# A change to a kernel

A Trainium2 kernel in raw Bass. Each change is traced through the code before it is run; then its result is given, and at the end why.

## The inputs

From the reference program:

~~~python
kernel_name = 'mk_vit_tower_cls_d1_tok_img1024_r4_1d1ebd'
~~~

The reference program's inputs, by name, type and shape:

~~~text
x: float32 [32, 256, 256, 1]
cls_tok: float32 [1, 1, 256]
L0_tok_Wa: float32 [1024, 1]
L0_tok_ba: float32 [1]
L0_tok_Wd1: float32 [3072, 3]
L0_tok_bd1: float32 [3]
L0_tok_Wd2: float32 [12288, 3]
L0_tok_bd2: float32 [3]
L0_tok_Wd3: float32 [49152, 3]
L0_tok_bd3: float32 [3]
L0_attn_w_qkv: float32 [256, 16, 192]
L0_attn_b_qkv: float32 [16, 192]
L0_attn_w_out: float32 [16, 64, 256]
L0_attn_b_out: float32 [256]
L0_ffn_w_gate: float32 [1024, 256]
L0_ffn_w_up: float32 [1024, 256]
L0_ffn_w_down: float32 [256, 1024]
~~~

## The kernel

This version passes the check below. Parts that the changes do not touch are left out, as marked.

~~~python
from contextlib import ExitStack
import concourse.bass as bass
from concourse import mybir
ALU = mybir.AluOpType
ACT = mybir.ActivationFunctionType
AX = mybir.AxisListType
F32 = mybir.dt.float32
F16 = mybir.dt.float16
P = 128
IMAGES, SIDE = 32, 256
HEADS, DH = 16, 64
INNER = 1024
T = SIDE // P
KC = SIDE // P
PAIRS = HEADS // 2
CLS = P
KW = SIDE + 1
W0 = P + 1
SCOLS = W0 + KW
WSCALE = 64.0
MAGIC = 1.5 * 2.0 ** 23
# ... lines 22 to 44 stand in the diff
    def settle(self):
        self.eng.wait_ge(self.sem, self.base + self.n)
    def link(self, ins):
        self.mark(ins)
        self.settle()
def pt_use(h, start):
# ... lines 51 to 53 left out
def vit_layer(nc, x, cls_tok, Wa, ba, Wd1, bd1, Wd2, bd2, Wd3, bd3, w_qkv, b_qkv, w_out, b_out,
              w_gate, w_up, w_down, c_cos, c_sin, c_rel, c_mask, c_row, c_avg, c_eye, out):
    with ExitStack() as ctx:
# ... lines 57 to 62 left out
        bias = sb("bias", [P, HEADS, 2 * W0])
        avg = sb("avg", [P, 3, P])
        eye = sb("eye", [P, P])
        eye16 = sb("eye16", [P, P], F16)
        ones = sb("ones", [P, P])
# ... lines 68 to 73 left out
        wgu = sb("wgu", [P, KC, 2 * INNER], F16)
# ... lines 75 to 79 left out
        g1 = sb("g1", [P, 3, T * 2 * 128])
        g2 = sb("g2", [P, 3, T * 2 * 64])
        g3 = sb("g3", [P, 4, T * 2 * 32])
        gbias = sb("gbias", [P, 10])
        fac = sb("fac", [P, 9])
        negh = sb("negh", [P, 1])
        magic = sb("magic", [P, 1])
        wsc = sb("wsc", [P, 16])
        xin = sb("xin", [P, T, SIDE])
        d1 = sb("d1", [P, T, 2, 128])
        d2 = sb("d2", [P, T, 2, 64])
        d3 = sb("d3", [P, T, 2, 32])
        part = sb("part", [P, 10])
        vtmp = sb("vtmp", [P, 768])
        zz = sb("zz", [P, 10])
# ... lines 95 to 103 left out
        ve = sb("ve", [P, T])
        rstd = sb("rstd", [P, T])
        xn = sb("xn", [P, T, SIDE])
        dots = u0[:, :, :].rearrange("p t n -> p (t n)")
# ... lines 108 to 124 left out
        ve2 = sb("ve2", [P, T])
        rstd2 = sb("rstd2", [P, T])
        xq = sb("xq", [P, T, SIDE], F16)
        xqt = sb("xqt", [P, KC, SIDE], F16)
        es = sb("es", [P, 24])
        th = sb("th", [P, 2, 512])
        xn2 = th[:, 0, :].rearrange("p (t n) -> p t n", t=T)
        q2 = sb("q2", [P, INNER], F16)
# ... lines 133 to 147 left out
        gu = carve(INNER)
# ... lines 149 to 168 left out
        psum = [ctx.enter_context(nc.psum_tensor(f"bank{i}", [P, 512], F32)) for i in range(8)]
        s_bank, pt_bank, o_bank, b_bank, g_bank, u_bank = psum[0:2], psum[2:4], psum[4], psum[5], psum[6], psum[7]
# ... lines 171 to 177 left out
        x_in, d_ready, sum_ready = sem("x_in"), sem("d_ready"), sem("sum_ready")
        z_ready, ez_ready, u_ready, syn_ready = sem("z_ready"), sem("ez_ready"), sem("u_ready"), sem("syn_ready")
        var_ready, rstd_ready, h_ready, hr_ready = sem("var_ready"), sem("rstd_ready"), sem("h_ready"), sem("hr_ready")
        hr_moved, xn_ready, chain_a = sem("hr_moved"), sem("xn_ready"), sem("chain_a")
        xt_ready, xth_done, xtl_done = sem("xt_ready"), sem("xth_done"), sem("xtl_done")
        qk_ready, rq_ready, t1_done, t2_ready, qk_done = sem("qk_ready"), sem("rq_ready"), sem("t1_done"), sem("t2_ready"), sem("qk_done")
        rot_done = [sem("rot_done0"), sem("rot_done1")]
        v_ready, vf_ready, vh_done, vl_done = sem("v_ready"), sem("vf_ready"), sem("vh_done"), sem("vl_done")
        s_ready, t_done, e_done, pt_ready = sem("s_ready"), sem("t_done"), sem("e_done"), sem("pt_ready")
        hi_done, pt_free, pv_done, ao_ready, rinv_ready = sem("hi_done"), sem("pt_free"), sem("pv_done"), sem("ao_ready"), sem("rinv_ready")
        op_ready, h2_done, var2_ready, rstd2_ready = sem("op_ready"), sem("h2_done"), sem("var2_ready"), sem("rstd2_ready")
        xq_ready, xqt_ready, xqt_done, coeffs = sem("xq_ready"), sem("xqt_ready"), sem("xqt_done"), sem("coeffs")
        g_ready, up_ready, th_done, gate_done, gu_done = sem("g_ready"), sem("up_ready"), sem("th_done"), sem("gate_done"), sem("gu_done")
        s2_ready, round_done, q2_ready, q2t_ready, q2t_done = sem("s2_ready"), sem("round_done"), sem("q2_ready"), sem("q2t_ready"), sem("q2t_done")
# ... lines 192 to 201 left out
            step(31, 1)
            step(32, 0)
            step(33, 1)
        def stages(s):
            if not isinstance(s, int):
                return True, True, True, True
# ... lines 208 to 213 stand in the diff
            return isinstance(i, int) and i == 0
        def rope_parts(par, g):
            if g < 4:
                return [(qt[par][:, 2 * g:2 * g + 2, :], slice(0, SIDE))]
            j = slice(2 * g - 8, 2 * g - 6)
            return [(kt[par][:, j, 0:P], slice(0, P)), (kt[par][:, j, P + 1:KW], slice(P, SIDE))]
        def weight_parts(wqk, wv, k):
            n = HEADS * DH
            for dst, q in ((wqk[:, k, 0:n], 0), (wqk[:, k, n:2 * n], 1), (wv[:, k, :], 2)):
                yield dst.rearrange("p (h d) -> p h d", h=HEADS), q
        block = ctx.enter_context(nc.Block())
        @block.sync
        def _(sp):
# ... lines 227 to 230 left out
            sp.dma_start(clsb, cls_tok[0, 0:1, :].broadcast_to([P, SIDE])).then_inc(const_in, 16)
            sp.dma_start(bo_row, b_out.unsqueeze(0)).then_inc(const_in, 16)
            for k, b in enumerate((bd1, bd2, bd3)):
                sp.dma_start(gbias[:, 3 * k:3 * k + 3], b.unsqueeze(0).broadcast_to([P, 3])).then_inc(const_in, 16)
            sp.dma_start(gbias[:, 9:10], ba.unsqueeze(0).broadcast_to([P, 1])).then_inc(const_in, 16)
# ... lines 236 to 249 left out
            sp.dma_start(rawd.rearrange("p (m n) -> p m n", n=INNER), w_down.rearrange("(m p) n -> p m n", p=P)).then_inc(ff_in, 16)
# ... lines 251 to 256 left out
            def rotate(b, g):
                sp.wait_ge(rq_ready, 8 * b + g + 1)
                fence(sp)
                if g >= 2 or not isinstance(b, int) or b > 0:
                    sp.wait_ge(qk_done, 8 * b + g - 1)
# ... lines 262 to 265 left out
            def step(s, par):
                has_a, has_b, has_c, has_e = stages(s)
                for k in range(SLOTS):
                    if k == 0 and has_c:
# ... lines 270 to 274 left out
                        sp.dma_start(hr2[:, 1 - par, :], hr[:, 1 - par, :]).then_inc(hr_moved, 16)
                    if k == 1 and (not isinstance(s, int) or s + 2 < IMAGES):
                        sp.wait_ge(d_ready, s + 2)
# ... lines 278 to 294 left out
        def _(pool):
            pool.memset(ones[:, :], 1.0).then_inc(fill_done, 1)
            pool.memset(negh[:, :], -0.5).then_inc(fill_done, 1)
            pool.memset(magic[:, :], MAGIC).then_inc(fill_done, 1)
            for l in range(3):
                pool.memset(fac[:, 3 * l:3 * l + 3], (0.125, 0.25, 0.5)[l]).then_inc(fill_done, 1)
            pool.memset(g3[:, 3, :], 0.0).then_inc(fill_done, 1)
            pool.wait_ge(fill_done, 2)
            pool.wait_ge(cls_var, 1)
            pool.tensor_tensor(rstd[:, 0:1], ve[:, 0:1], negh[:, :], ALU.pow).then_inc(cls_rstd, 1)
            pool.wait_ge(prep_done, 1)
            def coefficients(a):
                pool.wait_ge(x_in, 16 * (a + 1))
                if not isinstance(a, int) or a > 0:
                    pool.wait_ge(u_ready, a)
                pool.tensor_tensor(d1[:, :, 0, :], xin[:, :, 0::2], xin[:, :, 1::2], ALU.add).then_inc(coeffs, 1)
                pool.tensor_tensor(d1[:, :, 1, :], xin[:, :, 0::2], xin[:, :, 1::2], ALU.subtract).then_inc(coeffs, 1)
                pool.wait_ge(coeffs, 4 * a + 2)
                pool.tensor_tensor(d2[:, :, 0, :], d1[:, :, 0, 0::2], d1[:, :, 0, 1::2], ALU.add).then_inc(coeffs, 1)
                pool.tensor_tensor(d2[:, :, 1, :], d1[:, :, 0, 0::2], d1[:, :, 0, 1::2], ALU.subtract).then_inc(coeffs, 1)
                pool.wait_ge(coeffs, 4 * a + 4)
                pool.tensor_tensor(d3[:, :, 0, :], d2[:, :, 0, 0::2], d2[:, :, 0, 1::2], ALU.add)
                pool.tensor_tensor(d3[:, :, 1, :], d2[:, :, 0, 0::2], d2[:, :, 0, 1::2], ALU.subtract).then_inc(d_ready, 1)
# ... lines 318 to 323 stand in the diff
                        g = QK_SLOT.index(k - 1)
                        pool.wait_ge(rot_done[g % 2], 256 * s + 64 * (g // 2 + 1))
                        r = rot[:, g % 2]
                        pool.tensor_tensor(r, r, sin[:, :].unsqueeze(1).broadcast_to([P, 2, SIDE]), ALU.mult).then_inc(t2_ready, 1)
                        pool.wait_ge(t1_done, 8 * s + g + 1)
                        pool.wait_ge(t2_ready, 8 * s + g + 1)
                        for dst, cols in rope_parts(par, g):
                            ins = pool.tensor_tensor(dst, dst, rot[:, g % 2, :, cols], ALU.add)
                        ins.then_inc(qk_done, 1)
                    if has_b and k in V_SLOT:
                        v = V_SLOT.index(k)
                        t, n = v // 2, v % 2
# ... lines 336 to 347 stand in the diff
                        obb = ob[:, :].unsqueeze(1).broadcast_to([P, T, SIDE])
                        pool.wait_ge(h_ready, s + 2)
                        pool.tensor_tensor(hr[:, 1 - par, :].rearrange("p (t n) -> p t n", t=T), hh[:, :, :], obb, ALU.add).then_inc(hr_ready, 1)
            coefficients(0)
            each_step(pool, step)
        @block.scalar
        def _(act):
            def identity(dst, src, **kw):
                return act.activation(dst, src, ACT.Identity, **kw)
            def exps(c, h):
                r = tp[:, h % 4]
                for t in range(T):
                    act.wait_ge(t_done, 32 * c + 2 * h + t + 1)
                    cols = r[:, 0:W0] if t == 0 else r[:, W0:SCOLS]
                    act.activation(cols, cols, ACT.Exp, bias=nm[:, t, h:h + 1], scale=-1.0,
                                   accum_out=rs[:, t, h:h + 1]).then_inc(e_done, 1)
# ... lines 364 to 372 left out
                if not first(c):
                    act.wait_ge(op_ready, c)
                hi_of(c, at_use(g, last), at_h[:, :, 2 * g:2 * g + 2, :],
                      pt_bank[at_use(g, last) % 2][:, :].rearrange("p (t j n) -> p t j n", t=T, j=2))
            def step(s, par):
                has_a, has_b, has_c, has_e = stages(s)
# ... lines 379 to 386 stand in the diff
                        act.activation(q2t[:, :, :].rearrange("p j n -> p (j n)"), g_bank[:, :].bitcast(F16), ACT.Copy).then_inc(q2t_done, 1)
# ... lines 388 to 393 stand in the diff
                    if has_b and k in QK_SLOT:
                        g = QK_SLOT.index(k)
                        act.wait_ge(qk_ready, 8 * s + g + 1)
                        if g >= 2 or not isinstance(s, int) or s > 0:
                            act.wait_ge(t1_done, 8 * s + g - 1)
                            act.wait_ge(rot_done[g % 2], 256 * s + 64 * (g // 2))
                        q_scale = 1.0 / WSCALE / (3 * DH) ** 0.5 if g < 4 else 1.0 / WSCALE
                        identity(rq[:, g % 2, 0], b_bank[:, 0:SIDE], bias=bqk[:, 2 * g:2 * g + 1], scale=q_scale)
                        ins = identity(rq[:, g % 2, 1], b_bank[:, SIDE:512], bias=bqk[:, 2 * g + 1:2 * g + 2], scale=q_scale)
                        ins.then_inc(rq_ready, 1)
                    if has_a and k == SUM_SLOT + 1:
                        act.wait_ge(z_ready, s + 2)
                        act.activation(ez[:, :], zz[:, :], ACT.Exp).then_inc(ez_ready, 1)
                    if has_c:
                        pt_hi(c, k, start)
                    if k == 2 and has_e and not start:
# ... lines 410 to 427 stand in the diff
                        if n >= 2 or not start:
                            act.wait_ge(gu_done, 4 * e + n - 1)
                        act.activation(th[:, n % 2], g_bank[:, :], ACT.Tanh, scale=es[:, 6 + n // 2:7 + n // 2]).then_inc(th_done, 1)
            act.preload_act_table(ACT.Exp)
            act.wait_ge(wq_in, 16 * 9)
            for k in range(KC):
                for dst, q in weight_parts(wqk_h, wv_h, k):
                    act.activation(dst, raw[:, k, :, q * DH:(q + 1) * DH], ACT.Copy, scale=WSCALE).then_inc(w_hi, 1)
            act.activation(wo_h[:, :, :], rawo, ACT.Copy, scale=WSCALE).then_inc(w_hi, 1)
            for u in range(6):
                act.wait_ge(turned, u + 1)
                src = psum[u % 2][:, :].bitcast(F16)
                if u < 4:
                    ins = act.activation(wgu[:, u % 2, (u // 2) * INNER:(u // 2 + 1) * INNER], src, ACT.Copy)
# ... lines 442 to 447 left out
        def _(pe):
# ... lines 449 to 455 left out
            for lvl, (w, n) in enumerate(((rd3, 128), (rd2, 64), (rd1, 32))):
                plus, minus = row[2 * lvl], row[2 * lvl + 1]
                for t in range(T):
                    rows = slice(t * P, (t + 1) * P)
                    for lohi in range(2):
# ... lines 461 to 463 left out
                        bank = psum[u % 8][:, 0:3 * n]
# ... lines 465 to 480 left out
            pe.matmul(psum[1][:, 0:3], ones[:, :], wsc[:, 0:3], start=True, stop=True).then_inc(cls_turned, 1)
# ... lines 482 to 496 left out
            pe.matmul(psum[6][:, 0:SIDE], ones[0:1, :], bo_row, start=False, stop=True).then_inc(ob_ready, 1)
            pe.wait_ge(mean_ready, 1)
            for w in range(3):
                pe.wait_ge(tern_ready, w + 1)
                for k in range(2):
# ... lines 502 to 504 left out
                    bank = psum[u % 2][:, :].bitcast(F16)
# ... lines 506 to 515 left out
            def scores(c, h, par, start):
                half = slice(64 * (h % 2), 64 * (h % 2) + 64)
                if not start or h >= 2:
                    pe.wait_ge(t_done, 32 * c + 2 * h - 2)
                j = h // 2
                bank = s_bank[h % 2]
                pe.matmul(bank[:, 0:W0], qt[par][half, j, 0:P], kt[par][half, j, 0:W0], start=True, stop=True)
                pe.matmul(bank[:, W0:SCOLS], qt[par][half, j, P:SIDE], kt[par][half, j, :], start=True, stop=True).then_inc(s_ready, 1)
# ... lines 524 to 542 left out
            def values(c, h, par, start):
# ... lines 544 to 548 left out
                feat = slice(h * DH, (h + 1) * DH)
                for t in range(T):
                    dst = o_bank[:, t * SIDE + (h % 4) * DH:t * SIDE + (h % 4 + 1) * DH]
                    blocks = [(0, 0)] if t == 0 else [(1, 0), (2, 1)]
                    for n, (pb, kb) in enumerate(blocks):
                        ins = split3(dst, (ptr_h[:, h % 2, pb, :], ptr_l[:, h % 2, pb, :]),
                                     (vh[par][:, kb, feat], vl[par][:, kb, feat]), n == 0, n == len(blocks) - 1)
                ins.then_inc(pv_done, 1)
            def step(s, par):
                has_a, has_b, has_c, has_e = stages(s)
                start = isinstance(s, int) and s == 1
                a, c, e, cp = s + 1, s - 1, s - 1, 1 - par
                for k in range(SLOTS):
# ... lines 562 to 576 stand in the diff
                        pe.wait_ge(xq_ready, e + 1)
                        for kc in range(KC):
                            for t in range(T):
# ... lines 580 to 592 stand in the diff
                            pe.wait_ge(vf_ready, 4 * s)
                        for kc in range(KC):
                            for t in range(T):
                                ins = pe.transpose(b_bank[:, kc * SIDE + t * P:kc * SIDE + (t + 1) * P], xn[:, t, kc * P:(kc + 1) * P], eye[:, :])
                        ins.then_inc(xt_ready, 1)
                    if has_b and k in QK_SLOT:
                        g = QK_SLOT.index(k)
                        if g == 0:
                            pe.wait_ge(xtl_done, s + 1)
                        else:
                            pe.wait_ge(rq_ready, 8 * s + g)
                        for i in range(2):
                            chunk = slice((2 * g + i) * P, (2 * g + i + 1) * P)
                            for kc in range(KC):
                                ins = split3(b_bank[:, i * SIDE:(i + 1) * SIDE], (wqk_h[:, kc, chunk], wqk_l[:, kc, chunk]),
                                             (xt_h[:, kc, :], xt_l[:, kc, :]), kc == 0, kc == KC - 1)
                        ins.then_inc(qk_ready, 1)
                    if has_b and k in V_SLOT:
                        v = V_SLOT.index(k)
                        if v == 0 and has_a:
                            pe.wait_ge(h_ready, a + 1)
                        elif v == 0:
                            pe.wait_ge(rq_ready, 8 * s + 8)
                        elif v == 2 and has_e:
                            pe.wait_ge(out_ready, 2 * e + 1)
                        else:
                            pe.wait_ge(vf_ready, 4 * s + v)
                        t, cols = v // 2, slice((v % 2) * 512, (v % 2 + 1) * 512)
                        for kc in range(KC):
                            ins = split3(b_bank[:, :], (xt_h[:, kc, t * P:(t + 1) * P], xt_l[:, kc, t * P:(t + 1) * P]),
                                         (wv_h[:, kc, cols], wv_l[:, kc, cols]), kc == 0, kc == KC - 1)
                        ins.then_inc(v_ready, 1)
                    if has_a and k == SYN_SLOT:
                        if has_b:
                            pe.wait_ge(rq_ready, 8 * s + 8)
                        pe.wait_ge(u_ready, a + 1)
                        pe.matmul(b_bank[:, :], avg[:, 0, :], u1[:, :, :].rearrange("p t n -> p (t n)"), start=True, stop=False)
                        pe.matmul(b_bank[:, :], avg[:, 1, :], u2[:, :, :].rearrange("p t n -> p (t n)").unsqueeze(2).broadcast_to([P, T * 128, 2]), start=False, stop=False)
                        pe.matmul(b_bank[:, :], avg[:, 2, :], u3[:, :, :].rearrange("p t n -> p (t n)").unsqueeze(2).broadcast_to([P, T * 64, 4]), start=False, stop=True).then_inc(syn_ready, 1)
                    if has_c:
                        transposes(c, k, start)
                    if k == 2 and has_e and not start:
                        out_transposes(c - 1, 3, not has_c)
                    if has_c and k >= 6 and k % 4 == 2:
                        out_transposes(c, k // 4 - 1)
                    if has_e and k in OP_SLOT and not start:
                        t = OP_SLOT.index(k)
                        if t == 0:
                            pe.wait_ge(q2t_done, 2 * e)
                            pe.wait_ge(pt_free, 20 * (e - 1) + at_use(3, not has_c) + 1)
                        for j in range(PAIRS):
                            ins = split3(g_bank[:, t * SIDE:(t + 1) * SIDE], (at_h[:, t, j, :], at_l[:, t, j, :]),
# ... lines 645 to 663 stand in the diff
                            pe.wait_ge(gu_done, 4 * e + 4)
                        else:
                            pe.wait_ge(vf_ready, 4 * s + 2 if has_b else 4 * IMAGES)
                        pe.wait_ge(q2t_done, 2 * e + t + 1)
                        for j in range(INNER // P):
                            ins = pe.matmul((b_bank, u_bank)[t][:, 0:SIDE], q2t[:, j, :], wdn[:, j, :], start=j == 0, stop=j == INNER // P - 1)
                        ins.then_inc(down_ready, 1)
                    if has_c and k >= 1:
# ... lines 672 to 677 stand in the diff
            ts, tt, stt = dve.tensor_scalar, dve.tensor_tensor, dve.scalar_tensor_tensor
            prep_chain = Chain(dve, prep, 0)
            link, mark = prep_chain.link, prep_chain.mark
            dve.wait_ge(const_in, 16 * 15)
            link(dve.bn_stats(st[:, 0, :], clsb))
            link(dve.bn_aggr(mv[:, 0, :], st[:, 0, :]))
            ts(ve[:, 0:1], mv[:, 0, 1:2], 1e-5, None, ALU.add).then_inc(cls_var, 1)
            mark(dve.tensor_copy(eye16[:, :], eye[:, :]))
            for h in range(HEADS):
                slope = 2.0 ** (-0.5 * (h + 1)) * 8.0
                mark(stt(bias[:, h, :], rel, slope, mask, ALU.mult, ALU.add))
            dve.wait_ge(cls_rstd, 1)
            ts(xn2[:, 0, :], clsb, mv[:, 0, 0:1], rstd[:, 0:1], ALU.subtract, ALU.mult).then_inc(cls_normed, 1)
            for u in range(14):
                dve.wait_ge(spread_ready, u + 1)
                lvl, t, lohi = (u // 4, u // 2 % 2, u % 2) if u < 12 else (3, u - 12, 0)
                if lvl < 3:
                    n = 128 >> lvl
                    dst = (g1, g2, g3)[lvl][:, 0:3, :].rearrange("p o (t l c) -> p o t l c", t=T, l=2)[:, :, t, lohi, :]
# ... lines 697 to 703 left out
            for k, w in enumerate((rawg, rawu, rawd)):
                dve.tensor_reduce(wsc[:, k:k + 1], w, AX.X, ALU.add, apply_absolute_value=True).then_inc(abs_ready, 1)
            dve.wait_ge(cls_turned, 1)
            dve.tensor_copy(rot[:, 0, 0, :], psum[0][:, 0:KC * P]).then_inc(xct_ready, 1)
# ... lines 708 to 728 left out
            tt(vcls, psum[5][:, 0:PAIRS], bv[:, :], ALU.add).then_inc(vcls_ready, 1)
            link(ts(bqk[:, 0:PAIRS], bqk[:, 0:PAIRS], (3 * DH) ** -0.5, None, ALU.mult))
            for k, w in enumerate((rawg, rawu, rawd)):
# ... lines 732 to 735 left out
                ts(tern, w, -MAGIC, None, ALU.add).then_inc(tern_ready, 1)
# ... lines 737 to 743 left out
            dve.tensor_copy(gs[:, 40:41], magic[:, :]).then_inc(prep_done, 1)
            dve.wait_ge(prep_done, 1)
            ca, ce = Chain(dve, chain_a, CHAIN_A), Chain(dve, chain_e, CHAIN_E)
            def ttr(c, h, start):
                dve.wait_ge(s_ready, 16 * c + h + 1)
                if not start or h >= 4:
                    dve.wait_ge(pt_ready, 20 * c + pt_use(h - 4, start) + 1 if h >= 4 else 20 * c - 20 + pt_use(h + 12, False) + 1)
                fence(dve)
                r, bank = tp[:, h % 4], s_bank[h % 2]
                for t in range(T):
                    cols = slice(0, W0) if t == 0 else slice(W0, SCOLS)
                    b = bias[:, h, W0:2 * W0] if t == 0 else bias[:, h, 0:KW]
                    dve.tensor_tensor_reduce(r[:, cols], bank[:, cols], b, -1.0, 3.0e38, ALU.add, ALU.min,
                                             nm[:, t, h:h + 1]).then_inc(t_done, 1)
            def lo_of(c, use, dst, src, hi):
                dve.wait_ge(hi_done, 20 * c + use + 1)
                tt(dst, src, hi, ALU.subtract).then_inc(pt_free, 1)
# ... lines 761 to 763 left out
            def at_lo(c, g, last=False):
                feat = slice(2 * g, 2 * g + 2)
                lo_of(c, at_use(g, last), at_l[:, :, feat, :], pt_bank[at_use(g, last) % 2][:, :].rearrange("p (t j n) -> p t j n", t=T, j=2), at_h[:, :, feat, :])
            def normalise(c, g):
                dve.wait_ge(e_done, 32 * c + 8 * g + 8)
                dve.reciprocal(rinv[:, :, :], rs[:, :, 4 * g:4 * g + 4]).then_inc(rinv_ready, 1)
                dve.wait_ge(rinv_ready, 4 * c + g + 1)
                dve.wait_ge(pv_done, 16 * c + 4 * g + 4)
                if not first(c) or g >= 2:
# ... lines 773 to 781 stand in the diff
                           gs[:, 0:3].unsqueeze(2).broadcast_to([P, 3, 3]), ALU.subtract))
                ts(zz[:, 9:10], zz[:, 9:10], -1.0, None, ALU.mult).then_inc(z_ready, 1)
            def gate_scalars(a):
                dve.wait_ge(ez_ready, a + 1)
                ca.mark(dve.tensor_reduce(gs[:, 4:7], ez[:, 0:9].rearrange("p (l o) -> p l o", l=3), AX.X, ALU.add))
                ca.link(ts(gs[:, 7:8], ez[:, 9:10], 1.0, None, ALU.add))
                ca.link(dve.reciprocal(gs[:, 8:12], gs[:, 4:8]))
                fw = gs[:, 12:21]
                ca.link(tt(fw.rearrange("p (l o) -> p l o", l=3), ez[:, 0:9].rearrange("p (l o) -> p l o", l=3),
                           gs[:, 8:11].unsqueeze(2).broadcast_to([P, 3, 3]), ALU.mult))
                ca.link(tt(fw, fw, fac[:, :], ALU.mult))
                ca.mark(ts(gs[:, 21:24], gs[:, 14:21:3], -1.0, None, ALU.mult))
                ca.mark(tt(gs[:, 24:27], gs[:, 13:21:3], gs[:, 14:21:3], ALU.subtract))
                ca.mark(tt(gs[:, 27:30], gs[:, 14:21:3], gs[:, 13:21:3], ALU.subtract))
                ca.link(stt(gs[:, 30:31], gs[:, 11:12], 0.125, gs[:, 12:13], ALU.mult, ALU.subtract))
# ... lines 797 to 815 left out
            def combine_high(a):
# ... lines 817 to 824 left out
                stt(u1[:, :, 1::2], hi1, sc(29), w1, ALU.mult, ALU.add).then_inc(u_ready, 1)
            def norm_stats(chain, src, stats, agg, shifted, ready, index):
# ... lines 827 to 833 left out
                ts(shifted[:, :], agg[:, :, 1], 1e-5, None, ALU.add).then_inc(ready, 1)
            def quantise_tokens(e, ep):
                dve.wait_ge(rstd2_ready, e + 1)
# ... lines 837 to 839 left out
                ce.link(dve.tensor_reduce(es[:, 0:2], xn2[:, :, :], AX.X, ALU.max, apply_absolute_value=True))
                ce.link(ts(es[:, 0:2], es[:, 0:2], 1e-5, None, ALU.max))
                ce.link(dve.reciprocal(es[:, 2:4], es[:, 0:2]))
                ce.mark(ts(es[:, 4:6], es[:, 2:4], 127.0, None, ALU.mult))
                ce.mark(ts(es[:, 6:8], es[:, 0:2], wsc[:, 9:10], None, ALU.mult))
                ce.link(ts(es[:, 8:10], es[:, 0:2], wsc[:, 10:11], None, ALU.mult))
                ce.mark(tt(es[:, 10:12], es[:, 6:8], es[:, 8:10], ALU.mult))
            def round_tokens(e):
                ce.settle()
                for t in range(T):
                    ce.mark(ts(xn2[:, t, :], xn2[:, t, :], es[:, 4 + t:5 + t], MAGIC, ALU.mult, ALU.add))
                ce.settle()
                ts(xq[:, :, :], xn2[:, :, :], -MAGIC, None, ALU.add).then_inc(xq_ready, 1)
            def inner_scale(e, t):
                f = es[:, 10 + t:11 + t]
                ce.link(dve.tensor_reduce(es[:, 12 + t:13 + t], gu, AX.X, ALU.max, apply_absolute_value=True))
                ce.link(ts(es[:, 12 + t:13 + t], es[:, 12 + t:13 + t], f, 1e-5, ALU.mult, ALU.max))
                ce.link(dve.reciprocal(es[:, 14 + t:15 + t], es[:, 12 + t:13 + t]))
                ce.mark(ts(es[:, 20 + t:21 + t], es[:, 12 + t:13 + t], wsc[:, 11:12], None, ALU.mult))
                ts(es[:, 18 + t:19 + t], es[:, 14 + t:15 + t], f, 127.0, ALU.mult, ALU.mult).then_inc(s2_ready, 1)
            def step(s, par):
# ... lines 861 to 873 stand in the diff
                        stt(h2[:, ep, t, :], (b_bank, u_bank)[t][:, 0:SIDE], es[:, 20 + t:21 + t], h2[:, ep, t, :], ALU.mult, ALU.add).then_inc(out_ready, 1)
                        dve.wait_ge(out_ready, 2 * e + t + 1)
                        assert t == 0 or ce.n == CHAIN_E, ce.n
                    if has_e and not start and k == 1:
                        normalise(c - 1, 3)
                    if has_c and k >= 5 and k % 4 == 1:
                        normalise(c, k // 4 - 1)
                    if has_b and k == XT_SLOT:
                        dve.wait_ge(xth_done, s + 1)
                        tt(xt_l[:, :, :], b_bank[:, :].rearrange("p (k n) -> p k n", k=KC), xt_h[:, :, :], ALU.subtract).then_inc(xtl_done, 1)
                    if has_b and k in QK_SLOT:
                        g = QK_SLOT.index(k)
                        dve.wait_ge(rq_ready, 8 * s + g + 1)
                        for n, (dst, r) in enumerate(rope_parts(par, g)):
                            ins = tt(dst, rq[:, g % 2, :, r], cos[:, r].unsqueeze(1).broadcast_to([P, 2, r.stop - r.start]), ALU.mult)
                        ins.then_inc(t1_done, 1)
                    if has_b and k in V_SLOT:
                        v = V_SLOT.index(k)
                        t, cols = v // 2, slice((v % 2) * 512, (v % 2 + 1) * 512)
                        dve.wait_ge(v_ready, 4 * s + v + 1)
# ... lines 894 to 909 stand in the diff
                        gate_scalars(a)
                    if has_a and k == SUM_SLOT + 2:
                        combine_low(a)
                    if has_a and k == SUM_SLOT + 3:
                        combine_high(a)
                    if has_a and k == SYN_SLOT:
# ... lines 916 to 918 left out
                        tt(hh[:, :, :], b_bank[:, :].rearrange("p (t n) -> p t n", t=T), u0[:, :, :], ALU.add).then_inc(h_ready, 1)
                        dve.wait_ge(h_ready, a + 1)
                        norm_stats(ca, hh, st, mv, ve, var_ready, a)
                    if has_a and k == SYN_SLOT + 2:
                        dve.wait_ge(rstd_ready, a + 1)
                        for t in range(T):
                            ins = ts(xn[:, t, :], hh[:, t, :], mv[:, t, 0:1], rstd[:, t:t + 1], ALU.subtract, ALU.mult)
                        ins.then_inc(xn_ready, 1)
                        assert ca.n == CHAIN_A, ca.n
                    if has_c:
                        pt_lo(c, k, start)
                    if k == 2 and has_e and not start:
# ... lines 931 to 933 left out
                    if has_e and k == OP_SLOT[1]:
# ... lines 935 to 942 left out
                        else:
                            dve.wait_ge(op_ready, e)
                            dve.wait_ge(hr_moved, 16 * e)
                            stt(dst, g_bank[:, :].rearrange("p (t n) -> p t n", t=T), 1.0 / WSCALE,
                                hr2[:, par, :].rearrange("p (t n) -> p t n", t=T), ALU.mult, ALU.add).then_inc(h2_done, 1)
                            dve.wait_ge(h2_done, e + 1)
                        norm_stats(ce, dst, st2, mv2, ve2, var2_ready, e)
                    if has_e and k == XQ_SLOT:
                        quantise_tokens(e, ep)
                    if has_e and k == XQ_SLOT + 1:
                        round_tokens(e)
                    if has_e and k in Q2_SLOT:
                        t = Q2_SLOT.index(k)
                        dve.wait_ge(round_done, 2 * e + t + 1)
                        if not start or t == 1:
                            dve.wait_ge(q2t_ready, 2 * e + t)
                        ts(q2[:, :], gu, -MAGIC, None, ALU.add).then_inc(q2_ready, 1)
                    if has_e and k in GU_SLOT:
                        n = GU_SLOT.index(k)
                        t, cols = n // 2, slice((n % 2) * 512, (n % 2 + 1) * 512)
                        dve.wait_ge(th_done, 4 * e + n + 1)
                        dve.wait_ge(up_ready, 4 * e + n + 1)
                        stt(th[:, n % 2], th[:, n % 2], 1.0, g_bank[:, :], ALU.add, ALU.mult).then_inc(gate_done, 1)
                        dve.wait_ge(gate_done, 4 * e + n + 1)
                        tt(gu[:, cols], u_bank[:, :], th[:, n % 2], ALU.mult).then_inc(gu_done, 1)
# ... lines 968 to 973 stand in the diff
        'L0_ffn_w_down']
def shape_tables():
    import numpy as np
    freq = (1.0 / 10000.0 ** (np.arange(0, DH, 2, dtype=np.float32) / np.float32(DH))).astype(np.float32)
    angle = np.outer(freq, np.arange(1, SIDE + 1, dtype=np.float32)).astype(np.float32)
# ... lines 979 to 986 left out
    for lvl in range(3):
        block = 2 << lvl
        for r in range(SIDE):
            rows[r // block, 2 * lvl, r] = 1.0 / block
            rows[r // block, 2 * lvl + 1, r] = (1.0 if r % block < block // 2 else -1.0) / block
# ... lines 992 to 1012 left out
~~~

## The check

Each version is built for the chip and then run in the instruction-level simulator with its race detector on. The run must end, and the outputs must be finite and agree with the reference within bounds. A version can fail by a data race, a semaphore race, a deadlock, NaN or inf, wrong values, a read of memory that it has not written, or a refusal by the build. The simulator fills memory that was never written with NaN and refuses most reads of bytes that still belong to an earlier tile.

## Change 1, to the kernel above

~~~diff
--- before.py
+++ after.py
@@ -22,23 +22,25 @@
 SLOTS = 16
 QK_GROUPS = 8
 XT_SLOT = 0
-QK_SLOT = [1, 2, 3, 4, 5, 6, 7, 8]
+QK_SLOT = [1, 2, 3, 4, 5, 7, 8, 9]
 COEFF_SLOT = 12
-DOT_SLOT = {0: slice(0, 3), 1: slice(3, 6), 2: slice(6, 10)}
-SUM_SLOT, SYN_SLOT = 4, 9
+DOT_SLOT = {13: slice(0, 3), 14: slice(3, 6), 15: slice(6, 10)}
+SUM_SLOT, SYN_SLOT = 1, 6
 V_SLOT = [10, 11, 13, 14]
+AHEAD = 2
+SUM_BANK = (SUM_SLOT + AHEAD) % 2
 SUM_COLS = slice(400, 410)
 OP_SLOT = [3, 4]
 XQ_SLOT, XQT_SLOT = 5, 7
 GU_SLOT = [7, 8, 10, 11]
-Q2_SLOT = [9, 12]
-Q2T_SLOT, DOWN_SLOT = [10, 13], [12, 14]
+Q2_SLOT = [9, 13]
+Q2T_SLOT, DOWN_SLOT = [9, 13], [12, 14]
 CHAIN_A, CHAIN_E = 38, 23
 class Chain:
     def __init__(self, eng, sem, per_stage):
         self.eng, self.sem, self.per, self.base, self.n = eng, sem, per_stage, 0, 0
-    def begin(self, index):
-        self.base, self.n = index * self.per, 0
+    def begin(self, index, n=0):
+        self.base, self.n = index * self.per, n
     def mark(self, ins):
         ins.then_inc(self.sem, 1)
         self.n += 1
@@ -208,6 +210,10 @@
             return s + 1 < IMAGES, 0 <= s < IMAGES, 1 <= s <= IMAGES, 1 <= s
         def next_c(s):
             return not isinstance(s, int) or 0 <= s < IMAGES
+        def head_ahead(s, k):
+            if k + AHEAD < HEADS:
+                return (s - 1, k + AHEAD, isinstance(s, int) and s == 1) if stages(s)[2] else None
+            return (s, k + AHEAD - HEADS, isinstance(s, int) and s == 0) if next_c(s) else None
         def fence(eng):
             eng.sem_inc(fences, 1)
         def first(i):
@@ -318,6 +324,12 @@
             def step(s, par):
                 has_a, has_b, has_c, has_e = stages(s)
                 for k in range(SLOTS):
+                    if has_e and k == XQ_SLOT:
+                        pool.wait_ge(var2_ready, s)
+                        pool.tensor_tensor(rstd2[:, :], ve2[:, :], negh[:, :].broadcast_to([P, T]), ALU.pow).then_inc(rstd2_ready, 1)
+                    if has_a and k == SYN_SLOT + 1:
+                        pool.wait_ge(var_ready, s + 2)
+                        pool.tensor_tensor(rstd[:, :], ve[:, :], negh[:, :].broadcast_to([P, T]), ALU.pow).then_inc(rstd_ready, 1)
                     if k == COEFF_SLOT and (not isinstance(s, int) or s + 2 < IMAGES):
                         coefficients(s + 2)
                     if has_b and k - 1 in QK_SLOT:
@@ -336,12 +348,6 @@
                         pool.wait_ge(vh_done, 4 * s + v + 1)
                         cols = slice(n * 512, (n + 1) * 512)
                         pool.tensor_tensor(vl[par][:, t, cols], vf[:, :], vh[par][:, t, cols], ALU.subtract).then_inc(vl_done, 1)
-                    if has_e and k == XQ_SLOT - 1:
-                        pool.wait_ge(var2_ready, s)
-                        pool.tensor_tensor(rstd2[:, :], ve2[:, :], negh[:, :].broadcast_to([P, T]), ALU.pow).then_inc(rstd2_ready, 1)
-                    if has_a and k == SYN_SLOT + 1:
-                        pool.wait_ge(var_ready, s + 2)
-                        pool.tensor_tensor(rstd[:, :], ve[:, :], negh[:, :].broadcast_to([P, T]), ALU.pow).then_inc(rstd_ready, 1)
                     if has_a and k == SYN_SLOT + 2:
                         if not isinstance(s, int) or s >= 1:
                             pool.wait_ge(hr_moved, 16 * s)
@@ -379,8 +385,8 @@
                 start = isinstance(s, int) and s == 1
                 c, e = s - 1, s - 1
                 for k in range(SLOTS):
-                    if has_e and k in Q2T_SLOT:
-                        t = Q2T_SLOT.index(k)
+                    if has_e and k - 1 in Q2T_SLOT:
+                        t = Q2T_SLOT.index(k - 1)
                         act.wait_ge(q2t_ready, 2 * e + t + 1)
                         if not start or t == 1:
                             act.wait_ge(down_ready, 2 * e + t)
@@ -388,6 +394,10 @@
                     if has_e and k == XQT_SLOT:
                         act.wait_ge(xqt_ready, e + 1)
                         act.activation(xqt[:, :, :].rearrange("p k n -> p (k n)"), u_bank[:, 0:SIDE].bitcast(F16), ACT.Copy).then_inc(xqt_done, 1)
+                    if has_e and k in Q2_SLOT:
+                        t = Q2_SLOT.index(k)
+                        act.wait_ge(s2_ready, 2 * e + t + 1)
+                        identity(gu, gu, bias=magic[:, 0:1], scale=es[:, 18 + t:19 + t]).then_inc(round_done, 1)
                     if has_b and k == XT_SLOT:
                         act.wait_ge(xt_ready, s + 1)
                         act.activation(xt_h[:, :, :], b_bank[:, :].rearrange("p (k n) -> p k n", k=KC), ACT.Copy).then_inc(xth_done, 1)
@@ -410,18 +420,13 @@
                         at_hi(c - 1, 3, not has_c)
                     if has_c and k >= 6 and k % 4 == 2:
                         at_hi(c, k // 4 - 1)
-                    if has_c and k + 1 < HEADS:
-                        exps(c, k + 1)
-                    if next_c(s) and k + 1 == HEADS:
-                        exps(c + 1, 0)
+                    ahead = head_ahead(s, k)
+                    if ahead:
+                        exps(*ahead[:2])
                     if has_b and k in V_SLOT:
                         v = V_SLOT.index(k)
                         act.wait_ge(vf_ready, 4 * s + v + 1)
                         act.activation(vh[par][:, v // 2, (v % 2) * 512:(v % 2 + 1) * 512], vf[:, :], ACT.Copy).then_inc(vh_done, 1)
-                    if has_e and k in Q2_SLOT:
-                        t = Q2_SLOT.index(k)
-                        act.wait_ge(s2_ready, 2 * e + t + 1)
-                        identity(gu, gu, bias=magic[:, 0:1], scale=es[:, 18 + t:19 + t]).then_inc(round_done, 1)
                     if has_e and k in GU_SLOT:
                         n = GU_SLOT.index(k)
                         act.wait_ge(g_ready, 4 * e + n + 1)
@@ -562,15 +567,15 @@
                     if has_a and k == SUM_SLOT:
                         pe.wait_ge(chain_a, CHAIN_A * a + 10)
                         if has_c:
-                            pe.wait_ge(t_done, 32 * c + 2 * k)
-                        pe.matmul(s_bank[(SUM_SLOT + 1) % 2][:, SUM_COLS], ones[:, :], part[:, :], start=True, stop=True).then_inc(sum_ready, 1)
+                            pe.wait_ge(t_done, 32 * c + 2 * k + 2)
+                        pe.matmul(s_bank[SUM_BANK][:, SUM_COLS], ones[:, :], part[:, :], start=True, stop=True).then_inc(sum_ready, 1)
                     if has_a and k == SUM_SLOT + 2:
                         pe.wait_ge(chain_a, CHAIN_A * a + 11)
-                    if has_c and k + 1 < HEADS:
-                        scores(c, k + 1, cp, start)
-                    if next_c(s) and k + 1 == HEADS:
-                        pe.wait_ge(qk_done, 8 * s + 8)
-                        scores(c + 1, 0, par, isinstance(s, int) and s == 0)
+                    ahead = head_ahead(s, k)
+                    if ahead:
+                        if ahead[1] == 0:
+                            pe.wait_ge(qk_done, 8 * s + 8)
+                        scores(ahead[0], ahead[1], par if ahead[1] < AHEAD else cp, ahead[2])
                     if has_e and k == XQT_SLOT:
                         if not start:
                             pe.wait_ge(out_ready, 2 * e)
@@ -580,13 +585,6 @@
                                 at = kc * SIDE + t * P
                                 ins = pe.transpose(u_bank[:, :].bitcast(F16)[:, at:at + P], xq[:, t, kc * P:(kc + 1) * P], eye16[:, :])
                         ins.then_inc(xqt_ready, 1)
-                    if has_e and k in Q2T_SLOT:
-                        t = Q2T_SLOT.index(k)
-                        pe.wait_ge(gate_done, 4 * e + 2 * t + 2)
-                        pe.wait_ge(q2_ready, 2 * e + t + 1)
-                        for j in range(INNER // P):
-                            ins = pe.transpose(g_bank[:, :].bitcast(F16)[:, j * P:(j + 1) * P], q2[:, j * P:(j + 1) * P], eye16[:, :])
-                        ins.then_inc(q2t_ready, 1)
                     if has_b and k == XT_SLOT:
                         pe.wait_ge(xn_ready, s + 1)
                         if not isinstance(s, int) or s > 0:
@@ -645,19 +643,6 @@
                                          (wo_h[:, j, :], wo_l[:, j, :]), j == 0, j == PAIRS - 1)
                         if t == 1:
                             ins.then_inc(op_ready, 1)
-                    if has_e and k in GU_SLOT:
-                        n = GU_SLOT.index(k)
-                        t, half = n // 2, n % 2
-                        pe.wait_ge(xqt_done, e + 1)
-                        for bank, read, ready, base in ((g_bank, gate_done, g_ready, 0), (u_bank, gu_done, up_ready, INNER)):
-                            if n >= 1:
-                                pe.wait_ge(read, 4 * e + n)
-                            if n == 2 and bank is g_bank:
-                                pe.wait_ge(q2t_done, 2 * e + 1)
-                            for kc in range(KC):
-                                ins = pe.matmul(bank[:, :], xqt[:, kc, t * P:(t + 1) * P],
-                                                wgu[:, kc, base + half * 512:base + (half + 1) * 512], start=kc == 0, stop=kc == KC - 1)
-                            ins.then_inc(ready, 1)
                     if has_e and k in DOWN_SLOT:
                         t = DOWN_SLOT.index(k)
                         if t == 1:
@@ -672,6 +657,26 @@
                         values(c, k - 1, cp, start)
                     if has_e and not start and k == 0:
                         values(c - 1, HEADS - 1, par, False)
+                    if has_e and k in GU_SLOT:
+                        n = GU_SLOT.index(k)
+                        t, half = n // 2, n % 2
+                        pe.wait_ge(xqt_done, e + 1)
+                        for bank, read, ready, base in ((g_bank, gate_done, g_ready, 0), (u_bank, gu_done, up_ready, INNER)):
+                            if n >= 1:
+                                pe.wait_ge(read, 4 * e + n)
+                            if n == 2 and bank is g_bank:
+                                pe.wait_ge(q2t_done, 2 * e + 1)
+                            for kc in range(KC):
+                                ins = pe.matmul(bank[:, :], xqt[:, kc, t * P:(t + 1) * P],
+                                                wgu[:, kc, base + half * 512:base + (half + 1) * 512], start=kc == 0, stop=kc == KC - 1)
+                            ins.then_inc(ready, 1)
+                    if has_e and k in Q2T_SLOT:
+                        t = Q2T_SLOT.index(k)
+                        pe.wait_ge(gate_done, 4 * e + 2 * t + 2)
+                        pe.wait_ge(q2_ready, 2 * e + t + 1)
+                        for j in range(INNER // P):
+                            ins = pe.transpose(g_bank[:, :].bitcast(F16)[:, j * P:(j + 1) * P], q2[:, j * P:(j + 1) * P], eye16[:, :])
+                        ins.then_inc(q2t_ready, 1)
             each_step(pe, step)
         @block.vector
         def _(dve):
@@ -773,9 +778,19 @@
                     dve.wait_ge(pt_ready, 20 * c + at_use(g - 2) + 1 if g >= 2 else 20 * c - 20 + at_use(g + 2) + 1)
                 tt(ao[:, g % 2].rearrange("p t (h d) -> p t h d", h=4), o_bank[:, :].rearrange("p (t h d) -> p t h d", t=T, h=4),
                    rinv[:, :, :].unsqueeze(3).broadcast_to([P, T, 4, DH]), ALU.mult).then_inc(ao_ready, 1)
+            def dot_products(a, which):
+                if which.start == 0:
+                    ca.begin(a)
+                    dve.wait_ge(d_ready, a + 1)
+                for lvl, o in ((0, 0), (0, 1), (0, 2), (0, 3), (1, 0), (1, 1), (1, 2), (2, 0), (2, 1), (2, 2))[which]:
+                    g, d = ((g3, d3), (g2, d2), (g1, d1))[lvl]
+                    n = (128, 256, 512)[lvl]
+                    col = 9 if (lvl, o) == (0, 3) else 3 * lvl + o
+                    ca.link(dve.tensor_tensor_reduce(dots[:, 0:n], d[:, :, :, :].rearrange("p t l n -> p (t l n)"), g[:, o, :],
+                                                     1.0, 0.0, ALU.mult, ALU.add, part[:, col:col + 1]))
             def gates(a):
                 dve.wait_ge(sum_ready, a + 1)
-                ins = tt(zz[:, :], s_bank[(SUM_SLOT + 1) % 2][:, SUM_COLS], gbias[:, :], ALU.add)
+                ins = tt(zz[:, :], s_bank[SUM_BANK][:, SUM_COLS], gbias[:, :], ALU.add)
                 ca.link(ins)
                 ca.link(dve.tensor_reduce(gs[:, 0:3], zz[:, 0:9].rearrange("p (l o) -> p l o", l=3), AX.X, ALU.max))
                 ca.mark(tt(zz[:, 0:9].rearrange("p (l o) -> p l o", l=3), zz[:, 0:9].rearrange("p (l o) -> p l o", l=3),
@@ -861,13 +876,12 @@
                 has_a, has_b, has_c, has_e = stages(s)
                 start = isinstance(s, int) and s == 1
                 a, c, e, ep = s + 1, s - 1, s - 1, 1 - par
-                ca.begin(a)
+                ca.begin(a, 10)
                 ce.begin(e)
                 for k in range(SLOTS):
-                    if has_c and k + 1 < HEADS:
-                        ttr(c, k + 1, start)
-                    if next_c(s) and k + 1 == HEADS:
-                        ttr(c + 1, 0, isinstance(s, int) and s == 0)
+                    ahead = head_ahead(s, k)
+                    if ahead:
+                        ttr(*ahead)
                     if has_e and k - 1 in DOWN_SLOT:
                         t = DOWN_SLOT.index(k - 1)
                         dve.wait_ge(down_ready, 2 * e + t + 1)
@@ -894,16 +908,8 @@
                         if v > 0 or not isinstance(s, int) or s > 0:
                             dve.wait_ge(vl_done, 4 * s + v)
                         stt(vf[:, :], b_bank[:, :], 1.0 / WSCALE, vb[:, cols], ALU.mult, ALU.subtract).then_inc(vf_ready, 1)
-                    if has_a and k in DOT_SLOT:
-                        if k == 0:
-                            dve.wait_ge(d_ready, a + 1)
-                        for lvl, o in ((0, 0), (0, 1), (0, 2), (0, 3), (1, 0), (1, 1), (1, 2), (2, 0), (2, 1), (2, 2))[DOT_SLOT[k]]:
-                            g, d = ((g3, d3), (g2, d2), (g1, d1))[lvl]
-                            n = (128, 256, 512)[lvl]
-                            col = 9 if (lvl, o) == (0, 3) else 3 * lvl + o
-                            ca.mark(dve.tensor_tensor_reduce(dots[:, 0:n], d[:, :, :, :].rearrange("p t l n -> p (t l n)"), g[:, o, :],
-                                                             1.0, 0.0, ALU.mult, ALU.add, part[:, col:col + 1]))
-                            ca.settle()
+                    if k in DOT_SLOT and (not isinstance(s, int) or s + 2 < IMAGES):
+                        dot_products(s + 2, DOT_SLOT[k])
                     if has_a and k == SUM_SLOT:
                         gates(a)
                     if has_a and k == SUM_SLOT + 1:
@@ -968,6 +974,7 @@
                         dve.wait_ge(gu_done, 4 * e + n + 1)
                         if n % 2 == 1:
                             inner_scale(e, t)
+            dot_products(0, slice(0, 10))
             each_step(dve, step)
 _INS = ['x', 'cls_tok', 'L0_tok_Wa', 'L0_tok_ba', 'L0_tok_Wd1', 'L0_tok_bd1', 'L0_tok_Wd2', 'L0_tok_bd2', 'L0_tok_Wd3',
         'L0_tok_bd3', 'L0_attn_w_qkv', 'L0_attn_b_qkv', 'L0_attn_w_out', 'L0_attn_b_out', 'L0_ffn_w_gate', 'L0_ffn_w_up',
~~~

### Trace

1. The diff, in order.
- Constants: QK_SLOT becomes [1,2,3,4,5,7,8,9], DOT_SLOT moves to 13..15, SUM_SLOT 4→1, SYN_SLOT 9→6. AHEAD=2, SUM_BANK=(1+2)%2=1. Q2 and Q2T slots move. `Chain.begin` takes a start count.
- `head_ahead(s, k)` names the score head handled in slot k, two ahead instead of one.
- Pool: the two `pow` blocks (rstd2, rstd) go to the top of the slot, rstd2 in slot 5.
- ACT: the q2t copy runs one slot later, the Q2 rounding moves up, exps follow `head_ahead`.
- PE: the sum's t_done wait is 32c+2k+2, scores follow `head_ahead`, the Q2T and GU blocks move to the end of the slot.
- DVE: `dot_products` is a function run for image s+2. `gates` reads SUM_BANK, `ca.begin(a, 10)`, ttr follows `head_ahead`, and there is a prologue call for image 0.

2. Score heads. In step s, slots 0..13 give heads 2..15 of image s-1, and slots 14 and 15 give heads 0 and 1 of image s. Does the Q/K parity match? `par if ahead[1] < AHEAD else cp` takes par for heads 0 and 1 and cp otherwise, which is right. `pe.wait_ge(qk_done, 8 * s + 8)` sits before head 0, and head 1 follows on the same in-order stream. Bank reuse: head h waits for t_done 32c+2h-2, so head 3 waits for 32c+4, meaning heads 0 and 1 are read. Head 0 of image 1 waits for 30, meaning head 14 of image 0 is read. Closed.

3. The tp ring has four slots. ttr(c,h) waits for the pt_ready of head h-4, which PE transposes in slot h-4. DVE reaches ttr(h) in slot h-2, so PE is needed only two slots back. For h=0 in slot 14 the older head is 12, transposed in slot 12. No circle here.

4. Sum bank. Slot 1 waits for t_done 32c+4, writes bank 1 columns 400..409, then scores(3) writes columns 0..385 of the same bank. DVE runs ttr(3) before `gates`, so `gates` reads after scores(3) has ended. The next write to bank 1 is scores(5) in slot 3 = SUM_SLOT+2, behind `pe.wait_ge(chain_a, CHAIN_A * a + 11)`. With count 10 from the dots, 11 is the `zz` add itself. This matches, and the bank conflict question is closed by that line.

5. Dots. `dot_products(a, ...)` begins with base 38a, and the three calls link 3+3+4=10 times. The next step begins with `ca.begin(a, 10)`, so the waits continue at 38a+11. The scratch `dots` is u0. The `hh` add that reads u0 is in slot 6 on the same engine, with `dve.wait_ge(h_ready, a + 1)` after it, before slot 13. `part` was read by the sum matmul, whose sum_ready DVE awaited in slot 1. The d buffers for s+2 come from Pool in slot 12, behind u_ready s+2 from slot 4. In the prologue, image 0 needs d_ready 1, which `coefficients(0)` gives. Closed.

6. b_bank sharing, since QK and SYN both use it. The old order was QK groups 0..7 in slots 1..8, then SYN in slot 9. The new order is groups 0..4 in slots 1..5, SYN in slot 6, groups 5..7 in slots 7..9. Does SYN's guard fit the new place? The PE block is not in any hunk and reads:
`if has_a and k == SYN_SLOT:` / `if has_b:` / `pe.wait_ge(rq_ready, 8 * s + 8)`.
Only ACT raises rq_ready, once per group, after `act.wait_ge(qk_ready, 8 * s + g + 1)`. qk_ready is raised by PE's QK block, once per group.

7. Trips by hand.
- s=-1: has_a is true and has_b is `0 <= s` false. No wait on rq_ready, and SYN runs.
- s=0: has_a (1<32) and has_b are both true. PE issues groups 0..4 in slots 1..5, so qk_ready reaches 5, and ACT raises rq_ready to at most 5. In slot 6 PE waits for rq_ready ≥ 8. Group 5 is issued by PE in slot 7, after this wait on the same instruction stream. ACT in slot 7 waits for qk_ready 6, which never comes.
- Middle, s=10: PE would wait for 88 with at most 85 available.
- s=31: has_a is false, so SYN is absent.

8. Could a different instruction supply the three missing increments? The printed `.then_inc(rq_ready, 1)` stands only in ACT's QK branch, under `k in QK_SLOT`. SP waits on it in `rotate`. Could PE pass over the wait? The Trainium skill (Architecture — The Big Picture) describes each engine as having its own instruction stream and program counter, synchronised only by semaphores. The reordering that the TensorE page grants is LDWEIGHTS pulled ahead of in-flight MATMULs, while MATMULs stay in program order. Group 5's matmuls therefore do not pass the wait. The cycle is PE (slot 6, rq_ready 8) → ACT (group 5, qk_ready 6) → PE (slot 7). It closes on every schedule.

9. A further place behind it: in step 0, after SYN, group 5 waits only for `rq_ready, 8 * s + g` = 5 before overwriting b_bank. DVE's `hh` add reads that bank, and the h_ready wait stands only at V slot 10. With the guard at 8s+5 this would be an unordered overwrite in step 0, but there PE never gets past the wait to issue it. In step -1 there are no QK groups, so the race cannot appear there.

10. Remaining places, briefly. Pool's rstd in slot 7 follows DVE's SYN statistics in slot 6, and DVE's xn in slot 8 follows Pool. rstd2 in slot 5 waits for var2_ready from OP slot 4. Moving the q2t copy to slots 10 and 14 keeps its q2t_ready wait after PE's slots 9 and 13. New operands are the same forms with the same engines. No earlier fault is met in step -1 or in slots 0..5 of step 0.

11. Weighing: the b_bank overwrite of step 9 would be possible only past a wait that cannot be met. The wait in slot 6 of step 0 is certain on every schedule, asks for 8 where 5 is the most available, and is the first fault met. The forecast is a hang in the first step that has both a token image and a QK image.

Verdict before the run: it deadlocks (chance of passing: 3 in 100).

### Result

The version deadlocked.

~~~text
DeadlockException: Deadlock detected!
simulate(): machine quiescent with 7 timeline(s) still parked — deadlock:
  Core 0: ACT waits for PE, PE waits for ACT.
  The program has branches, so an instruction said to be still to come may never run.
  Core 0: ACT is stuck at I-1249 (EventSemaphore, just before kernel.py:362): qk_ready (Sem141) is 5 and must be >= 6. PE I-3105 (Matmult, kernel.py:456) would add 1, but comes 15 instructions after I-3089, where PE is stuck; 42 more instructions would add to it.
  Core 0: PE is stuck at I-3089 (EventSemaphore, just before kernel.py:627): rq_ready (Sem142) is 5 and must be >= 8. ACT I-1251 (Activation, kernel.py:362) would add 1, but comes 2 instructions after I-1249, where ACT is stuck; 42 more instructions would add to it.
  Core 0: DVE is stuck at I-7156 (EventSemaphore, just before kernel.py:925): syn_ready (Sem130) is 1 and must be >= 2. PE I-3092 (Matmult, kernel.py:629) would add 1, but comes 3 instructions after I-3089, where PE is stuck; 4 more instructions would add to it.
  Core 0: PL is stuck at I-718 (TensorTensor, kernel.py:332): var_ready (Sem131) is 1 and must be >= 2. DVE I-7166 (TensorScalarPtr, kernel.py:849) would add 1, but comes 7 instructions after I-7156, where DVE is stuck; 4 more instructions would add to it.
  Core 0: SP is stuck at I-131 (EventSemaphore, just before kernel.py:271): rq_ready (Sem142) is 5 and must be >= 6. ACT I-1251 (Activation, kernel.py:362) would add 1, but comes 2 instructions after I-1249, where ACT is stuck; 42 more instructions would add to it.
~~~

## Trying a fix

Steps 6 to 8 found this fault: in step 0, PE at SYN wants rq_ready 8 while ACT has given 5, and ACT wants qk_ready 6. Step 9's overwrite must be closed too: group 5 needs h_ready, and V slot 10 needs rq_ready 8s+8, formerly implied by SYN.

~~~diff
--- before.py
+++ after.py
@@ -27,4 +27,5 @@
 DOT_SLOT = {13: slice(0, 3), 14: slice(3, 6), 15: slice(6, 10)}
 SUM_SLOT, SYN_SLOT = 1, 6
+SYN_GROUP = sum(q < SYN_SLOT for q in QK_SLOT)
 V_SLOT = [10, 11, 13, 14]
 AHEAD = 2
@@ -600,4 +601,6 @@
                         else:
                             pe.wait_ge(rq_ready, 8 * s + g)
+                        if has_a and g == SYN_GROUP:
+                            pe.wait_ge(h_ready, a + 1)
                         for i in range(2):
                             chunk = slice((2 * g + i) * P, (2 * g + i + 1) * P)
@@ -608,7 +611,5 @@
                     if has_b and k in V_SLOT:
                         v = V_SLOT.index(k)
-                        if v == 0 and has_a:
-                            pe.wait_ge(h_ready, a + 1)
-                        elif v == 0:
+                        if v == 0:
                             pe.wait_ge(rq_ready, 8 * s + 8)
                         elif v == 2 and has_e:
@@ -623,5 +624,5 @@
                     if has_a and k == SYN_SLOT:
                         if has_b:
-                            pe.wait_ge(rq_ready, 8 * s + 8)
+                            pe.wait_ge(rq_ready, 8 * s + SYN_GROUP)
                         pe.wait_ge(u_ready, a + 1)
                         pe.matmul(b_bank[:, :], avg[:, 0, :], u1[:, :, :].rearrange("p t n -> p (t n)"), start=True, stop=False)
~~~

SYN now asks for the five groups issued before it. Group 5 overwrites b_bank only after the `hh` add, and V begins only after ACT has read group 7. The new h_ready wait in PE's slot 7 needs DVE's slot 6, whose printed waits are met by PE through SYN, so no new circle shows. The left-out lines and the later moved slots, never reached in the failed run, could hide another fault; a pass is likelier than not. Chance of passing: 82 in 100.

The patched version passed the check.

The run confirms that the cycle is gone and no other fault shows in the simulator; the patched version was not run on a chip. The patch cures the fault: the kept `rq_ready` wait at group 5 repeats SYN's own wait where SYN runs and adds no order there. No part of the change is given up; group 5 cannot overlap the `hh` add. The forecast's "never reached in the failed run" is too wide: step -1 ran the dots in slots 13 to 15.

## Why change 1 failed

A wait cannot be met by an increment that stands behind it in its own stream, directly or through another engine that needs that stream. The rule comes from the code and the message; since the Trainium skill (Architecture — The Big Picture) has engines meet only through semaphores, a chip would hang too.

In the passing kernel all eight Q/K groups stood in slots 1 to 8, ahead of SYN in slot 9, which protected this wait.

The trace in hindsight. The forecast was right, and steps 6 to 8 decided it.

The overwrite of `b_bank` in step 9 did not occur in the failing run, since PE stops first; the patched version adds an `h_ready` wait at exactly that group. Steps 3 and 10 lean partly on left-out lines (the bodies of `transposes` and `pt_use`, part of `norm_stats`). In the failing run the compute engines got no further than slots 6 and 7 of step 0, so it settles nothing of the steps with has_c; the passing run of the patched version shows no fault there.

To carry over. When slots of a software pipeline are moved, recount every semaphore target against the increments that the moved order can still produce ahead of the wait, and check that each reader of a shared PSUM bank is still awaited before the next writer.
